# A change to a kernel

A Trainium2 kernel in raw Bass. Each change is traced through the code before it is run; then its result is given, and at the end why.

## The inputs

From the reference program:

~~~python
kernel_name = 'mk_cond_resid_d1_seqx_r4_1c5ae6'
~~~

The reference program's inputs, by name, type and shape:

~~~text
x: float32 [128, 64, 256]
cond_1024: float32 [128, 256]
L0_cond_w_q: float32 [256, 256]
L0_cond_b_q: float32 [256]
L0_cond_w_k: float32 [256, 256]
L0_cond_b_k: float32 [256]
L0_cond_w_v: float32 [256, 256]
L0_cond_b_v: float32 [256]
L0_cond_w_o: float32 [256, 256]
L0_cond_b_o: float32 [256]
L0_cond_w_f1: float32 [256, 1024]
L0_cond_b_f1: float32 [1024]
L0_cond_w_f2: float32 [1024, 256]
L0_cond_b_f2: float32 [256]
L0_cond_w_ada: float32 [256, 1536]
L0_cond_b_ada: float32 [1536]
~~~

## The kernel

This version passes the check below. Parts that the changes do not touch are left out, as marked.

~~~python
import math
from contextlib import ExitStack
import numpy as np
import concourse.bass as bass
# ... lines 5 to 10 stand in the diff
P = 128
EPS = 1e-7
EPS2 = 1e-14
LN_TINY = 1e-18
# ... lines 15 to 20 stand in the diff
def after(eng, sem, count):
    if isinstance(count, int) and count <= 0:
        return
    eng.wait_ge(sem, count)
def build(nc, x, cond, w_q, b_q, w_k, b_k, w_v, b_v, w_o, b_o, w_f1, b_f1, w_f2, b_f2, w_ada, b_ada, out):
    B, S, D = x.shape
    FF = w_f1.shape[1]
    H = 16
    HD = D // H
    C = D // P
    FC = FF // P
    TB = P // S
# ... lines 33 to 45 stand in the diff
        def ps(name, shape):
            return ctx.enter_context(nc.psum_tensor(name, shape, F32))
        def sem(name):
            return ctx.enter_context(nc.semaphore(name))
        mod_dram = nc.dram_tensor("mod_rows", (B, 6 * D), F32).ap()
# ... lines 51 to 53 left out
        at = [0]
# ... lines 55 to 57 left out
        w1 = scratch(C * FF).rearrange("p (c n) -> p c n", c=C)
        w1T = scratch(FC * D).rearrange("p (c n) -> p c n", c=FC)
        w2 = scratch(FC * D).rearrange("p (c n) -> p c n", c=FC)
        b1rep = scratch(FC * P).rearrange("p (c n) -> p c n", c=FC)
        wada = scratch(C * 6 * D).rearrange("p (c n) -> p c n", c=C)
        bada = scratch(6 * D)
        ada = scratch(6 * D)
        condr = scratch(D)
        condT = scratch(D).rearrange("p (c n) -> p c n", c=C)
        b1col = scratch(FC)
        b1row = scratch(P)[0:FC, :]
        wqkv = sb("wqkv", [P, C, 3 * D])
        wo = sb("wo", [P, C, D])
        wff = sb("wff", [P, C, 2 * D])
        w1b = sb("w1b", [P, C])
        bqkv = sb("bqkv", [P, 3 * D])
        bo = sb("bo", [P, D])
        b2 = sb("b2", [P, D])
# ... lines 76 to 81 stand in the diff
        mod = sb("mod", [P, 2, 2 * D])
        gate = sb("gate", [P, 2, D])
        lnx = sb("lnx", [P, D])
        t = sb("t", [P, D])
        tT = sb("tT", [P, 2, C, P])
# ... lines 87 to 90 left out
        ct = sb("ct", [P, 2])
        hs = sb("hs", [P, NF])
        lnh = sb("lnh", [P, NF])
        y0 = sb("y0", [P, NF])
        nw = sb("nw", [P, 4, NF])
# ... lines 96 to 108 stand in the diff
        junk = sb("junk", [P, 4, D], BF16)
        c_fac = sb("c_fac", [P, NF])
        c_lim = sb("c_lim", [P, 3])
        c_three = sb("c_three", [P, NF])
        c_mhalf = sb("c_mhalf", [P, 2])
        c_half = sb("c_half", [P, 2])
        c_one = sb("c_one", [P, 2])
# ... lines 116 to 126 stand in the diff
        ct2 = sb("ct2", [P, 2, 2])
        rh = sb("rh", [P, 2])
        rf = sb("rf", [P, 2])
        cf = sb("cf", [P, 2])
        parts = sb("parts", [P, 3, 2])
# ... lines 132 to 136 left out
        fst = sb("fst", [P, 3, 2])
        fin = sb("fin", [P, 11, 2])
        na = sb("na", [P, 2])
        th = sb("th", [P, 2])
        al2 = sb("al2", [P, 2])
# ... lines 142 to 157 stand in the diff
        w1T_psum = sem("w1T_psum"); w1T_made = sem("w1T_made"); b1rep_made = sem("b1rep_made")
        ffw_psum = sem("ffw_psum"); ffw_made = sem("ffw_made")
        zeros_set = sem("zeros_set")
        bn_done = sem("bn_done")
        vec_step = sem("vec_step"); vec_asks = sem("vec_asks"); act_answers = sem("act_answers")
        mod_in = [sem(f"mod_in{k}") for k in range(2)]
        gate_in = [sem(f"gate_in{k}") for k in range(2)]
        ln_half = sem("ln_half"); t_ready = sem("t_ready"); t_squared = sem("t_squared")
        rt_ready = sem("rt_ready"); ln_rows = sem("ln_rows"); ct_ready = sem("ct_ready")
        tT_psum = sem("tT_psum"); tT_ready = sem("tT_ready")
# ... lines 168 to 174 stand in the diff
        oT_psum = sem("oT_psum"); oT_ready = sem("oT_ready")
        z_psum = sem("z_psum"); z_ready = sem("z_ready"); zg_ready = sem("zg_ready")
        xg_summed = sem("xg_summed"); z_squared = sem("z_squared"); zg_squared = sem("zg_squared")
        stats_kept = sem("stats_kept")
        factors_made = sem("factors_made")
# ... lines 180 to 183 left out
        ct2_ready = sem("ct2_ready"); t2T_psum = sem("t2T_psum"); t2T_ready = sem("t2T_ready")
# ... lines 185 to 195 left out
        x_t = x.rearrange("(t b) s d -> (b s) t d", b=TB)
        out_t = out.rearrange("(t b) s d -> (b s) t d", b=TB)
        def bcast(vec, n):
            return vec.rearrange("(a n) -> a n", a=1).broadcast_to([P, n])
        def mod_rows(i, lo, hi, b):
            return mod_dram[bass.ds(TB * i + b, 1), lo:hi].broadcast_to([S, hi - lo])
        L_A, L_B, L_C, L_D, L_H, L_L = 0, 1, 2, 3, 4, 5
# ... lines 203 to 214 left out
        def count(n):
            return min(n, T) if isinstance(n, int) else n
        def run_tiles(eng, slot):
            run_slots(eng, slot, FIRST, T, T + L_L)
        def run_pairs(eng, slot):
            run_slots(eng, slot, FIRST2, HALF, HALF + M_C)
        def on(h, off, lag, items=T):
            return not isinstance(h, int) or 0 <= 2 * h + off - lag < items
        def on2(h, off, lag):
            return on(h, off, lag, HALF)
        block = ctx.enter_context(nc.Block())
        @block.sync
        def _(sp):
            sp.dma_start(condr, cond[:, :]).then_inc(cond_in, 16)
# ... lines 229 to 236 left out
            def slot(h, off):
                if on(h, off, L_A):
                    i, k = 2 * h + off, off % 2
                    after(sp, t_ready, i - 1)
                    for b in range(TB):
                        sp.dma_start(mod[S * b:S * b + S, k, 0:2 * D], mod_rows(i, 0, 2 * D, b)).then_inc(mod_in[k], 16)
                if on(h, off, L_H):
                    i, k = 2 * h + off - L_H, (off - L_H) % 2
                    after(sp, zg_ready, i - 1)
                    for b in range(TB):
                        sp.dma_start(gate[S * b:S * b + S, k, :], mod_rows(i, 2 * D, 3 * D, b)).then_inc(gate_in[k], 16)
            run_tiles(sp, slot)
            def slot2(h, off):
                if on2(h, off, M_A):
                    i = 2 * h + off - M_A
                    after(sp, t2_ready, 2 * i)
                    for j in range(2):
                        for b in range(TB):
                            sp.dma_start(mod[S * b:S * b + S, j, :], mod_rows(2 * i + j, 3 * D, 5 * D, b)).then_inc(mod2_in[j], 16)
                if on2(h, off, M_B):
                    i = 2 * h + off - M_B
                    after(sp, fg_ready, 2 * i)
                    for j in range(2):
                        for b in range(TB):
                            sp.dma_start(gate[S * b:S * b + S, j, :], mod_rows(2 * i + j, 5 * D, 6 * D, b)).then_inc(gate2_in[j], 16)
                if on2(h, off, M_C):
                    i = 2 * h + off - M_C
                    sp.wait_ge(out_ready, 2 * i + 2)
                    sp.dma_start(out_t[:, bass.ds(2 * i, 2), :], x_all[:, bass.ds(2 * i, 2), :]).then_inc(out_stored, 16)
            sp.wait_ge(t_ready, T)
            sp.wait_ge(zg_ready, T)
            run_pairs(sp, slot2)
            sp.wait_ge(out_stored, 16 * HALF)
        @block.gpsimd
        def _(pool):
            pool.memset(ident[:, :], 0.0).then_inc(ident_made, 1)
# ... lines 273 to 283 stand in the diff
            pool.memset(c_half[:, :], 0.5)
            pool.memset(c_one[:, :], 1.0)
# ... lines 286 to 295 stand in the diff
            def token_root(i, k):
                pool.wait_ge(t_squared, i + 1)
                after(pool, ct_ready, i - 1)
                pool.tensor_tensor(rt[:, k:k + 1], ss_t[:, k:k + 1], c_mhalf[:, 0:1], ALU.pow).then_inc(rt_ready, 1)
            def head_roots(i):
# ... lines 301 to 305 left out
                pool.tensor_tensor(nw[:, 1, :], nw[:, 0, :], hs[:, :], ALU.mult).then_inc(newton, 1)
                pool.wait_ge(newton, 4 * i + 2)
                pool.tensor_tensor(nw[:, 2, :], nw[:, 1, :], c_three[:, :], ALU.subtract).then_inc(newton, 1)
                pool.wait_ge(newton, 4 * i + 3)
                pool.tensor_tensor(nw[:, 3, :], nw[:, 2, :], y0[:, :], ALU.mult).then_inc(newton, 1)
# ... lines 311 to 322 stand in the diff
                    keep_stats(2 * h + off - L_L)
                if on(h, off, L_D):
                    head_roots(2 * h + off - L_D)
            run_tiles(pool, slot)
            def token_roots2(i, k):
# ... lines 328 to 334 left out
            def output_factors(i):
# ... lines 336 to 362 left out
                pool.tensor_tensor(parts[:, 0, :], arrays[:, XX1, bass.ds(2 * i, 2)], y2, ALU.mult).then_inc(parts_ready, 1)
                pool.tensor_tensor(parts[:, 1, :], c1, y2, ALU.add).then_inc(parts_ready, 1)
                pool.tensor_tensor(parts[:, 2, :], arrays[:, OMX1, bass.ds(2 * i, 2)], kap, ALU.mult).then_inc(parts_ready, 1)
            def add_x(i, j):
                n = 2 * i + j
                pool.wait_ge(yo_ready, n + 1)
                xt = x_all[:, bass.ds(n, 1), :].rearrange("p a d -> p (a d)")
# ... lines 370 to 383 left out
        def _(act):
            act.dma_start(w1, w_f1.rearrange("(c p) n -> p c n", p=P)).then_inc(w1_in, 16)
            act.dma_start(w2, w_f2.rearrange("(c p) n -> p c n", p=P)).then_inc(w2_in, 16)
            act.dma_start(b1row, b_f1.rearrange("(c n) -> c n", n=P)).then_inc(b1_in, 16)
            for k, (w, b) in enumerate(((w_q, b_q), (w_k, b_k), (w_v, b_v))):
                act.dma_start(wqkv[:, :, k * D:k * D + D], w.rearrange("(c p) n -> p c n", p=P)).then_inc(wqkv_in, 16)
                act.dma_start(bqkv[:, k * D:k * D + D], bcast(b, D)).then_inc(wqkv_in, 16)
            for k in range(FC // 2):
                act.wait_ge(w1T_psum, k + 1)
                act.activation(w1T[:, 2 * k:2 * k + 2, :].rearrange("p c n -> p (c n)"),
                               s_bank[2 + k % 2][:, :], ACT.Copy).then_inc(w1T_made, 1)
            def rsq():
# ... lines 396 to 400 left out
                act.activation(row(W2_), row(W1_), ACT.Exp, scale=-0.5).then_inc(act_answers, 1)
            def elementwise(f, src, dst):
                asked[0] += 1
                act.wait_ge(vec_asks, asked[0])
                act.activation(row(dst), row(src), f).then_inc(act_answers, 1)
            asked, rsqs = [0], [0]
            act.wait_ge(consts_made, 1)
            act.preload_act_table_set("natural_log_exp_and_others")
# ... lines 409 to 418 stand in the diff
                act.activation(oT[:, :, :].rearrange("p c n -> p (c n)"), p_oz[:, 0:D], ACT.Copy).then_inc(oT_ready, 1)
# ... lines 420 to 426 stand in the diff
                act.activation(usq[:, :], u[:, :], ACT.Square).then_inc(u_squared, 1)
            def square_t(i, k):
                act.wait_ge(t_ready, i + 1)
                after(act, rt_ready, i - 1)
                after(act, t_squared, i)
                act.activation(junk[:, 0, :], t[:, :], ACT.Square, accum_out=ss_t[:, k:k + 1]).then_inc(t_squared, 1)
            def inverse_norms(i):
# ... lines 434 to 438 left out
                act.activation(y0[:, :], lnh[:, :], ACT.Exp, scale=-0.5).then_inc(y0_ready, 1)
            def square_z(i):
                act.wait_ge(z_ready, i + 1)
                after(act, stats_kept, i)
                after(act, z_squared, i)
                act.activation(junk[:, 1, :], z[:, :], ACT.Square, accum_out=st[:, 0:1]).then_inc(z_squared, 1)
                act.wait_ge(zg_ready, i + 1)
                after(act, zg_squared, i)
                act.activation(junk[:, 2, :], g_all[:, bass.ds(i, 1), :].rearrange("p a d -> p (a d)"),
                               ACT.Square, accum_out=st[:, 3:4]).then_inc(zg_squared, 1)
# ... lines 449 to 461 stand in the diff
                if on(h, off, L_L):
                    evac_oT(2 * h + off - L_L)
                if on(h, off, L_B):
                    evac_tT(2 * h + off - L_B, (off - L_B) % 2)
                if on(h, off, L_D):
                    square_u(2 * h + off - L_D)
                if on(h, off, L_A):
                    square_t(2 * h + off - L_A, (off - L_A) % 2)
                if on(h, off, L_D):
                    inverse_norms(2 * h + off - L_D)
                if on(h, off, L_L):
# ... lines 473 to 478 stand in the diff
            elementwise(ACT.Tanh, W7, W8)
            act.preload_act_table_set("natural_log_exp_and_others")
            rsq()
            elementwise(ACT.Ln, W7, W8)
            rsq()
            def scale_x(i, j):
                n = 2 * i + j
                after(act, x1_ready, n - 1)
                act.activation(xa[:, j, :], x_all[:, bass.ds(n, 1), :].rearrange("p a d -> p (a d)"), ACT.Copy,
                               scale=arrays[:, ALPHA, bass.ds(n, 1)]).then_inc(xa_ready, 1)
            def square_t2(i, j, k):
                n = 2 * i + j
                act.wait_ge(t2_ready, n + 1)
                after(act, rt2_ready, i)
                after(act, t2_squared, n - 1)
                act.activation(junk2[:, 0, j, :], t2[:, k, j, :], ACT.Square, accum_out=ss2[:, j:j + 1]).then_inc(t2_squared, 1)
# ... lines 495 to 501 stand in the diff
                after(act, parts_ready, 3 * i)
                after(act, ff_squared, n - 1)
                act.activation(junk2[:, 1, j, :], ff[:, j, :], ACT.Square, accum_out=fst[:, 0, j:j + 1]).then_inc(ff_squared, 1)
            def square_fg(i, j):
                n = 2 * i + j
                act.wait_ge(fg_ready, n + 1)
                after(act, fg_squared, n - 1)
                act.activation(junk2[:, 2, j, :], fg[:, j, :], ACT.Square, accum_out=fst[:, 1, j:j + 1]).then_inc(fg_squared, 1)
# ... lines 510 to 513 left out
            def scale_x1(i, j):
# ... lines 515 to 517 left out
                act.activation(xo[:, j, :], g_all[:, bass.ds(n, 1), :].rearrange("p a d -> p (a d)"), ACT.Copy,
                               scale=al2[:, j:j + 1]).then_inc(xo_ready, 1)
# ... lines 520 to 538 left out
            act.wait_ge(factors_made, 1)
            run_pairs(act, slot2)
        @block.tensor
        def _(pe):
# ... lines 543 to 551 stand in the diff
                for m in range(4):
                    fc, c = 2 * k + m // 2, m % 2
                    mm = pe.transpose(s_bank[2 + k % 2][:, m * P:m * P + P], w1[:, c, fc * P:fc * P + P], ident[:, :])
                mm.then_inc(w1T_psum, 1)
            pe.wait_ge(wada_in, 16)
            pe.wait_ge(condT_made, 1)
            for n, bank in enumerate((p_qkv[:, 0:512], p_qkv[:, 512:1024], p_oz[:, :])):
                for c in range(C):
                    mm = pe.matmul(bank, condT[:, c, :], wada[:, c, n * 512:n * 512 + 512], start=c == 0, stop=c == C - 1)
            mm.then_inc(ada_psum, 1)
            pe.wait_ge(w1T_made, FC // 2)
            pe.wait_ge(w2_in, 16)
            pe.wait_ge(b1rep_made, 2)
            pe.wait_ge(ada_made, 3)
            def inner_sum(dst, lhs, rhs):
                for fc in range(FC):
                    mm = pe.matmul(dst, lhs(fc), rhs(fc), start=fc == 0, stop=fc == FC - 1)
                return mm
            for m in range(C):
# ... lines 571 to 619 stand in the diff
                pe.wait_ge(tT_ready, i + 1)
                after(pe, u_ready, i)
                for lo, hi in ((0, 2 * D), (2 * D, 3 * D)):
                    for c in range(C):
# ... lines 624 to 644 stand in the diff
                if on(h, off, L_C):
                    qkv(2 * h + off - L_C, (off - L_C) % 2)
                if on(h, off, L_H):
                    attend(2 * h + off - L_H, (off - L_H) % 2)
            run_tiles(pe, slot)
            def transpose_t2(i, k):
# ... lines 651 to 657 stand in the diff
                after(pe, f1_ready, 2 * (i - 1))
                after(pe, hh_ready, i - 1)
                bank = (p_qkv, p_s)[k]
                for c in range(C):
                    pe.matmul(bank[:, 512 * j:512 * j + 512], t2T[:, k, j, c, :], wff[:, c, :], start=c == 0, stop=c == C - 1)
                for c in range(C):
                    mm = pe.matmul(s_bank[2 + k][:, j:j + 1], t2T[:, k, j, c, :], w1b[:, c:c + 1], start=c == 0, stop=c == C - 1)
                mm.then_inc(ff_psum, 1)
# ... lines 666 to 668 left out
                    transpose_t2(i, k)
                    for j in range(2):
                        inner(i, j, k)
            pe.wait_ge(factors_made, 1)
# ... lines 673 to 681 stand in the diff
            dve.wait_ge(bada_in, 16)
            for n, bank in enumerate((p_qkv[:, 0:512], p_qkv[:, 512:1024], p_oz[:, :])):
                dve.tensor_tensor(ada[:, n * 512:n * 512 + 512], bank, bada[:, n * 512:n * 512 + 512], ALU.add).then_inc(ada_made, 1)
            dve.wait_ge(ada_made, 3)
# ... lines 686 to 688 left out
            for k in range(8):
                dve.wait_ge(x_in[k], 16)
                with dve.Fori(n * k, n * k + n) as i:
                    dve.bn_stats(bn[:, bass.ds(i, 1), :].rearrange("p a n -> p (a n)"),
                                 x_all[:, bass.ds(i, 1), :].rearrange("p a d -> p (a d)")).then_inc(bn_done, 1)
            dve.wait_ge(ffw_psum, 1)
# ... lines 695 to 703 stand in the diff
                steps[0] += 1
                dve.wait_ge(vec_step, steps[0])
            def tt(dst, a, b, f):
                step(dve.tensor_tensor(row(dst), row(a), row(b), f))
# ... lines 708 to 723 left out
            def log_map_factor(dst, xx):
# ... lines 725 to 729 left out
                step(dve.reciprocal(row(W6), row(W6)))
# ... lines 731 to 741 left out
                tt(W10, W10, W8, ALU.subtract)
# ... lines 743 to 751 left out
            part = lambda k: bn[:, :, k]
            add = lambda dst, a, b, f: step(dve.tensor_tensor(row(dst), a, b, f))
            add(MEAN, part(1), part(4), ALU.add)
            ts(MEAN, MEAN, 0.5, ALU.mult)
            add(W0, part(1), part(4), ALU.subtract)
            add(W1_, part(2), part(5), ALU.add)
# ... lines 758 to 760 left out
            tt(W1_, MEAN, MEAN, ALU.mult)
            stt(XX, W1_, float(D), W0, ALU.mult, ALU.add)
            ts(OMX, XX, -1.0, ALU.mult, 1.0, ALU.add)
            log_map_factor(W12, XX)
# ... lines 765 to 771 stand in the diff
            def modulate(i, k, half):
                dve.wait_ge(mod_in[k], 32 * half + 32)
                after(dve, t_ready, i)
                dve.scalar_tensor_tensor(out=lnx[:, :], in0=tile_of(x_all, i), scalar=arrays[:, MEAN, bass.ds(i, 1)],
                                         in1=mod[:, k, D:2 * D], op0=ALU.subtract, op1=ALU.mult).then_inc(ln_half, 1)
# ... lines 777 to 779 left out
                dve.scalar_tensor_tensor(out=t[:, :], in0=lnx[:, :], scalar=arrays[:, R1, bass.ds(i, 1)],
                                         in1=mod[:, k, 0:D], op0=ALU.mult, op1=ALU.add).then_inc(t_ready, 1)
            def project(i, k):
                dve.wait_ge(rt_ready, i + 1)
                after(dve, u_ready, i - 1)
                dve.tensor_scalar(ct[:, k:k + 1], rt[:, k:k + 1], AM, 1.0, ALU.mult, ALU.min).then_inc(ct_ready, 1)
# ... lines 786 to 792 stand in the diff
            def sum_squares(i):
                dve.wait_ge(u_squared, i + 1)
                after(dve, roots_ready, i)
                dve.tensor_reduce(hs[:, 0:3 * H], usq[:, :].rearrange("p (a d) -> p a d", d=HD), AX.X, ALU.add).then_inc(heads_summed, 1)
                dve.wait_ge(heads_summed, i + 1)
# ... lines 798 to 810 stand in the diff
                after(dve, zg_ready, i)
                dve.tensor_tensor(z[:, :], p_oz[:, 0:D], bo[:, :], ALU.add).then_inc(z_ready, 1)
                dve.wait_ge(z_ready, i + 1)
                dve.wait_ge(gate_in[k], 32 * half + 32)
                after(dve, stats_kept, i)
                dve.scalar_tensor_tensor(out=tile_of(g_all, i), in0=z[:, :], scalar=1.0, in1=gate[:, k, :],
                                         op0=ALU.mult, op1=ALU.mult, accum_out=st[:, 1:2]).then_inc(zg_ready, 1)
                dve.wait_ge(zg_ready, i + 1)
# ... lines 819 to 846 stand in the diff
                    project(2 * h + off - L_D, (off - L_D) % 2)
                if on(h, off, L_A):
                    modulate(2 * h + off - L_A, (off - L_A) % 2, h + (off - L_A) // 2)
                if on(h, off, L_D):
                    sum_squares(2 * h + off - L_D)
                if on(h, off, L_L):
                    gate_z(2 * h + off - L_L, (off - L_L) % 2, h + (off - L_L) // 2)
                if on(h, off, L_D):
                    scale_heads(2 * h + off - L_D, (off - L_D) % 2)
# ... lines 856 to 860 left out
            ts(W4, W4, AM, ALU.mult, 1.0, ALU.min)
# ... lines 862 to 876 left out
            step(dve.reciprocal(row(W12), row(W12)))
# ... lines 878 to 883 left out
            step(dve.scalar_tensor_tensor(out=row(W10), in0=sm(3), scalar=1.0 / D, in1=row(W10), op0=ALU.mult, op1=ALU.subtract))
            tt(W11, W9, MEAN, ALU.mult)
            step(dve.scalar_tensor_tensor(out=row(W11), in0=sm(2), scalar=1.0 / D, in1=row(W11), op0=ALU.mult, op1=ALU.subtract))
# ... lines 887 to 908 left out
            def first_sum(i, j):
# ... lines 910 to 912 left out
                dve.scalar_tensor_tensor(out=g, in0=g, scalar=arrays[:, BETA, bass.ds(n, 1)], in1=xa[:, j, :],
                                         op0=ALU.mult, op1=ALU.add).then_inc(x1_ready, 1)
            def modulate2(i, j, k):
# ... lines 916 to 919 left out
                dve.scalar_tensor_tensor(out=lnx[:, :], in0=tile_of(g_all, n), scalar=arrays[:, MEAN1, bass.ds(n, 1)],
                                         in1=mod[:, j, D:2 * D], op0=ALU.subtract, op1=ALU.mult).then_inc(ln2_half, 1)
# ... lines 922 to 925 left out
                dve.scalar_tensor_tensor(out=t2[:, k, j, :], in0=lnx[:, :], scalar=arrays[:, R2, bass.ds(n, 1)],
                                         in1=mod[:, j, 0:D], op0=ALU.mult, op1=ALU.add).then_inc(t2_ready, 1)
            def inner_square(i, k):
                bank, tw = (p_qkv, p_s)[k], s_bank[2 + k]
                for j in range(2):
# ... lines 931 to 934 left out
                    dve.scalar_tensor_tensor(out=junk2[:, 3, j, :], in0=bank[:, 512 * j + D:512 * j + 2 * D], scalar=1.0,
                                             in1=t2[:, k, j, :], op0=ALU.mult, op1=ALU.mult,
# ... lines 937 to 939 left out
                dve.tensor_scalar(ct2[:, k, :], rt2[:, :], AM, 1.0, ALU.mult, ALU.min).then_inc(ct2_ready, 1)
# ... lines 941 to 950 left out
                dve.tensor_scalar(hh[:, 1, :], hh[:, 2, :], bb[:, 0:1], None, ALU.add).then_inc(hh_ready, 1)
            def inner_factors(i, k):
# ... lines 953 to 955 left out
                dve.tensor_scalar(ch[:, :], rh[:, :], AM, 1.0, ALU.mult, ALU.min).then_inc(ch_ready, 1)
                dve.wait_ge(ch_ready, i + 1)
                dve.tensor_tensor(ca[:, :], ch[:, :], ct2[:, k, :], ALU.mult).then_inc(ca_ready, 1)
            def mlp_output(i, j, k):
# ... lines 960 to 962 left out
                dve.scalar_tensor_tensor(out=f1[:, j, :], in0=(p_qkv, p_s)[k][:, 512 * j:512 * j + D], scalar=ca[:, j:j + 1],
# ... lines 964 to 967 left out
                dve.scalar_tensor_tensor(out=ff[:, j, :], in0=b12[:, :], scalar=ch[:, j:j + 1], in1=f1[:, j, :],
# ... lines 969 to 974 left out
                dve.tensor_tensor(fg[:, j, :], ff[:, j, :], gate[:, j, :], ALU.mult).then_inc(fg_ready, 1)
                dve.wait_ge(fg_ready, n + 1)
                after(dve, parts_ready, 3 * i)
                dve.scalar_tensor_tensor(out=junk[:, j, :], in0=tile_of(g_all, n), scalar=1.0, in1=fg[:, j, :],
                                         op0=ALU.mult, op1=ALU.mult, accum_out=fst[:, 2, j:j + 1]).then_inc(xf_summed, 1)
            def output_clip(i):
                dve.wait_ge(rf_ready, i + 1)
                after(dve, parts_ready, 3 * i)
                dve.tensor_scalar(cf[:, :], rf[:, :], AM, 1.0, ALU.mult, ALU.min).then_inc(cf_ready, 1)
            def sum_factors(i):
# ... lines 985 to 992 left out
                dve.reciprocal(den[:, 2, :], den[:, 1, :]).then_inc(den_step, 1)
# ... lines 994 to 998 left out
            def second_sum(i, j):
# ... lines 1000 to 1003 left out
                dve.scalar_tensor_tensor(out=yo[:, j, :], in0=fg[:, j, :], scalar=be2[:, j:j + 1], in1=xo[:, j, :],
# ... lines 1005 to 1040 left out
~~~

## The check

Each version is built for the chip and then run in the instruction-level simulator with its race detector on. The run must end, and the outputs must be finite and agree with the reference within bounds. A version can fail by a data race, a semaphore race, a deadlock, NaN or inf, wrong values, a read of memory that it has not written, or a refusal by the build. The simulator fills memory that was never written with NaN and refuses most reads of bytes that still belong to an earlier tile.

## Change 1, to the kernel above

~~~diff
--- before.py
+++ after.py
@@ -5,6 +5,7 @@
 from concourse import mybir
 F32 = mybir.dt.float32
 BF16 = mybir.dt.bfloat16
+F16 = mybir.dt.float16
 ALU = mybir.AluOpType
 ACT = mybir.ActivationFunctionType
 AX = mybir.AxisListType
@@ -15,6 +16,7 @@
 LN_EPS = 1e-6
 MAX_ARG = float(np.float32(1.0 - 1e-5))
 AM = 0.5 * math.log((1 + MAX_ARG) / (1 - MAX_ARG))
+QK_UP = 64.0
 SERIES_BELOW = 0.25
 def _beta(a, b):
     return math.exp(math.lgamma(a) + math.lgamma(b) - math.lgamma(a + b))
@@ -33,13 +35,11 @@
     T = B // TB
     HALF = T // 2
     RATIO = _beta(HD / 2, 0.5) / _beta(D / 2, 0.5)
+    G = H // 2
     VW = HD + 1
     NF = 3 * H + 3
     SCALE = 1.0 / math.sqrt(HD)
     assert TB == 2 and C == 2 and H == 16 and HD == 16
-    def head_of(o):
-        j, c, p = o // 4, o // 2 % 2, o % 2
-        return 8 * c + 2 * j + p
     with ExitStack() as ctx:
         def sb(name, shape, dt=F32):
             return ctx.enter_context(nc.sbuf_tensor(name, shape, dt))
@@ -76,6 +76,7 @@
         b12 = sb("b12", [P, D])
         bb = sb("bb", [P, 1])
         ident = sb("ident", [P, P])
+        ident16 = sb("ident16", [P, P], F16)
         bn = sb("bn", [P, T, 6])
         arrays = sb("arrays", [P, 26, T])
         stats = sb("stats", [P, T, 4])
@@ -96,13 +97,13 @@
         roots = sb("roots", [P, NF])
         rlim = sb("rlim", [P, 3])
         fac = sb("fac", [P, 3 * H])
-        qz = sb("qz", [P, 2, D])
-        kk = sb("kk", [P, D])
-        v = sb("v", [P, 2, H, VW])
-        qkT = sb("qkT", [P, 6, P])
-        pT = sb("pT", [P, H, P])
-        rden = sb("rden", [P, H])
-        o = sb("o", [P, D])
+        qk = sb("qk", [P, 2 * D])
+        qk4 = sb("qk4", [P, 2, H, 4, HD], F16)
+        v = sb("v", [P, 2, H, TB, VW])
+        qkT = sb("qkT", [P, 2, G, P], F16)
+        pT = sb("pT", [P, 2, G, S])
+        rden = sb("rden", [S, H, TB])
+        o = sb("o", [S, TB, H, HD])
         oT = sb("oT", [P, C, P])
         z = sb("z", [P, D])
         st = sb("st", [P, 4])
@@ -116,11 +117,13 @@
         c_two = sb("c_two", [P, 2])
         c_eps2 = sb("c_eps2", [P, 2])
         c_tiny = sb("c_tiny", [P, 1])
-        pT_flat = pT[:, :, :].rearrange("p h n -> p (h n)")
-        f1, ff, fg, xo = (pT_flat[:, 2 * D * n:2 * D * n + 2 * D].rearrange("p (j d) -> p j d", j=2) for n in range(4))
+        f1, ff = (pT[:, n, :, :].rearrange("p g n -> p (g n)").rearrange("p (j d) -> p j d", j=2) for n in range(2))
+        fg = qk[:, :].rearrange("p (j d) -> p j d", j=2)
+        xo = u[:, 0:2 * D].rearrange("p (j d) -> p j d", j=2)
         yo = usq[:, 0:2 * D].rearrange("p (j d) -> p j d", j=2)
         xa = sb("xa", [P, 2, D])
-        t2 = sb("t2", [P, 2, 2, D])
+        t2 = qkT[:, :, :, :].rearrange("p a g n -> p (a g n)").bitcast(F32).rearrange(
+            "p (k j d) -> p k j d", k=2, j=2)
         t2T = sb("t2T", [P, 2, 2, C, P])
         ss2 = sb("ss2", [P, 2])
         rt2 = sb("rt2", [P, 2])
@@ -142,16 +145,18 @@
         be2 = sb("be2", [P, 2])
         junk2 = wqkv[:, :, :].rearrange("p c n -> p (c n)")[:, 0:4 * D].bitcast(BF16).rearrange(
             "p (a j d) -> p a j d", a=4, j=2)
-        p_to = ps("p_to", [P, 512])
+        p_t = ps("p_t", [P, 512])
+        p_o = ps("p_o", [P, 1024])
         p_oz = ps("p_oz", [P, 512])
         p_qkv = ps("p_qkv", [P, 1024])
-        p_s = ps("p_s", [P, 2048])
-        s_bank = [p_s[:, 512 * n:512 * n + 512] for n in range(4)]
+        p_s = ps("p_s", [P, 1024])
+        s_bank = [p_s[:, 0:512], p_s[:, 512:1024], p_o[:, 0:512], p_o[:, 512:1024]]
+        p_qkT = p_s[:, :].bitcast(F16).rearrange("p (a g n) -> p a g n", a=2, g=G)
         cond_in = sem("cond_in"); wada_in = sem("wada_in"); bada_in = sem("bada_in")
         w1_in = sem("w1_in"); w2_in = sem("w2_in"); b1_in = sem("b1_in")
         wqkv_in = sem("wqkv_in"); rows_in = sem("rows_in")
         x_in = [sem(f"x_in{k}") for k in range(8)]
-        ident_made = sem("ident_made"); consts_made = sem("consts_made")
+        ident_made = sem("ident_made"); ident16_made = sem("ident16_made"); consts_made = sem("consts_made")
         condT_psum = sem("condT_psum"); condT_made = sem("condT_made")
         ada_psum = sem("ada_psum"); ada_made = sem("ada_made"); ada_plus = sem("ada_plus")
         ada_stored = sem("ada_stored")
@@ -168,7 +173,7 @@
         qkv_psum = sem("qkv_psum"); u_ready = sem("u_ready"); u_squared = sem("u_squared")
         heads_summed = sem("heads_summed"); rows_summed = sem("rows_summed"); roots_ready = sem("roots_ready"); rlim_ready = sem("rlim_ready")
         ln_taken = sem("ln_taken"); y0_ready = sem("y0_ready"); newton = sem("newton"); fac_ready = sem("fac_ready")
-        qk_ready = sem("qk_ready"); v_ready = sem("v_ready")
+        qk_ready = sem("qk_ready"); high_ready = sem("high_ready"); low_ready = sem("low_ready"); again_ready = sem("again_ready"); v_ready = sem("v_ready")
         qkT_psum = sem("qkT_psum"); qkT_ready = sem("qkT_ready")
         s_psum = sem("s_psum"); p_ready = sem("p_ready")
         o_psum = sem("o_psum"); rden_ready = sem("rden_ready"); o_ready = sem("o_ready")
@@ -273,11 +278,11 @@
             pool.wait_ge(ident_made, 1)
             pool.affine_select(out=ident[:, :], in_=ident[:, :], compare_op=ALU.not_equal, fill=1.0,
                                base=0, pattern=[[-1, P]], channel_multiplier=1).then_inc(ident_made, 1)
-            pool.memset(c_fac[:, 0:2 * H], -0.5 * AM)
+            pool.memset(c_fac[:, 0:2 * H], -0.5 * AM * QK_UP)
             pool.memset(c_fac[:, 2 * H:3 * H], -0.5 * AM / RATIO)
-            pool.memset(c_fac[:, 3 * H:3 * H + 2], -0.5 * AM * RATIO)
+            pool.memset(c_fac[:, 3 * H:3 * H + 2], -0.5 * AM * RATIO * QK_UP)
             pool.memset(c_fac[:, 3 * H + 2:NF], -0.5 * AM)
-            pool.memset(c_lim[:, 0:2], RATIO)
+            pool.memset(c_lim[:, 0:2], RATIO * QK_UP)
             pool.memset(c_lim[:, 2:3], 1.0)
             pool.memset(c_three[:, :], 3.0)
             pool.memset(c_mhalf[:, :], -0.5)
@@ -286,10 +291,10 @@
             pool.memset(c_two[:, :], 2.0)
             pool.memset(c_eps2[:, :], EPS2)
             pool.memset(c_tiny[:, :], LN_TINY).then_inc(consts_made, 1)
-            pool.memset(qz[:, :, :], 0.0)
-            pool.memset(pT[:, :, :], 0.0)
-            pool.memset(v[:, :, :, :], 1.0).then_inc(zeros_set, 1)
             pool.wait_ge(consts_made, 1)
+            for n, (b, c, value) in enumerate(((0, 0, 1.0), (0, 1, 0.0), (1, 0, 0.0), (1, 1, 1.0))):
+                after(pool, zeros_set, n)
+                pool.memset(v[S * b:S * b + S, :, :, c, :], value).then_inc(zeros_set, 1)
             pool.dma_start(wo[:, :, :], w_o.rearrange("(c p) n -> p c n", p=P)).then_inc(rows_in, 16)
             pool.dma_start(bo[:, :], bcast(b_o, D)).then_inc(rows_in, 16)
             pool.dma_start(b2[:, :], bcast(b_f2, D)).then_inc(rows_in, 16)
@@ -311,12 +316,21 @@
                 pool.wait_ge(newton, 4 * i + 4)
                 after(pool, fac_ready, i)
                 pool.tensor_tensor(roots[:, :], nw[:, 3, :], c_fac[:, :], ALU.mult).then_inc(roots_ready, 1)
+            def low_parts(i):
+                pool.wait_ge(high_ready, i + 1)
+                pool.wait_ge(qk_ready, 2 * i + 2)
+                after(pool, qkT_psum, i)
+                low = bass.AP(qk4[:, :, :, :, :].tensor, 2 * HD, [[8 * H * HD, P], [4 * H * HD - HD, 2], [4 * HD, H], [1, HD]])
+                pool.tensor_tensor(low, qk[:, :].rearrange("p (a h d) -> p a h d", a=2, d=HD), qk4[:, :, :, 0, :],
+                                   ALU.subtract).then_inc(low_ready, 1)
             def keep_stats(i):
                 pool.wait_ge(z_squared, i + 1)
                 pool.wait_ge(zg_squared, i + 1)
                 pool.wait_ge(xg_summed, i + 1)
                 pool.tensor_copy(stats[:, bass.ds(i, 1), :].rearrange("p a n -> p (a n)"), st[:, :]).then_inc(stats_kept, 1)
             def slot(h, off):
+                if on(h, off, L_H):
+                    low_parts(2 * h + off - L_H)
                 if on(h, off, L_C):
                     token_root(2 * h + off - L_C, (off - L_C) % 2)
                 if on(h, off, L_L):
@@ -409,10 +423,16 @@
             rsq()
             elementwise(ACT.Ln, W7, W8)
             rsq()
+            def high_parts(i):
+                act.wait_ge(qk_ready, 2 * i + 2)
+                after(act, qkT_psum, i)
+                after(act, low_ready, i)
+                after(act, again_ready, 2 * i)
+                act.activation(qk4[:, :, :, 0, :], qk[:, :].rearrange("p (a h d) -> p a h d", a=2, d=HD), ACT.Copy).then_inc(high_ready, 1)
             def evac_qkT(i):
                 act.wait_ge(qkT_psum, i + 1)
                 after(act, s_psum, i)
-                act.activation(qkT[:, :, :].rearrange("p a n -> p (a n)"), p_s[:, 0:6 * P], ACT.Copy).then_inc(qkT_ready, 1)
+                act.activation(qkT[:, :, :, :].rearrange("p a g n -> p (a g n)"), p_s[:, :].bitcast(F16), ACT.Copy).then_inc(qkT_ready, 1)
             def evac_oT(i):
                 act.wait_ge(oT_psum, i + 1)
                 after(act, z_psum, i)
@@ -420,7 +440,7 @@
             def evac_tT(i, k):
                 act.wait_ge(tT_psum, i + 1)
                 after(act, qkv_psum, i - 1)
-                act.activation(tT[:, k, :, :].rearrange("p c n -> p (c n)"), p_to[:, 0:D], ACT.Copy).then_inc(tT_ready, 1)
+                act.activation(tT[:, k, :, :].rearrange("p c n -> p (c n)"), p_t[:, 0:D], ACT.Copy).then_inc(tT_ready, 1)
             def square_u(i):
                 act.wait_ge(u_ready, i + 1)
                 after(act, heads_summed, i)
@@ -449,13 +469,8 @@
             def exp_scores(i):
                 act.wait_ge(s_psum, i + 1)
                 after(act, o_psum, i)
-                act.wait_ge(zeros_set, 1)
-                for b in range(TB):
-                    half = slice(S * b, S * b + S)
-                    act.activation(pT[half, :, half].rearrange("p (j o) q -> p j o q", j=4),
-                                   p_s[half, :].rearrange("p (j n) -> p j n", j=4)[:, :, 0:4 * S].rearrange(
-                                       "p j (o q) -> p j o q", q=S),
-                                   ACT.Exp, scale=SCALE).then_inc(p_ready, 1)
+                act.activation(pT[:, :, :, :].rearrange("p e g n -> p (e g n)"), p_s[:, :],
+                               ACT.Exp, scale=SCALE / (QK_UP * QK_UP)).then_inc(p_ready, 1)
             def slot(h, off):
                 if on(h, off, L_H):
                     evac_qkT(2 * h + off - L_H)
@@ -473,6 +488,8 @@
                     square_z(2 * h + off - L_L)
                 if on(h, off, L_H):
                     exp_scores(2 * h + off - L_H)
+                if on(h, off, L_D):
+                    high_parts(2 * h + off - L_D)
             run_tiles(act, slot)
             rsq()
             rsq()
@@ -495,7 +512,7 @@
             def evac_t2T(i, k):
                 act.wait_ge(t2T_psum, i + 1)
                 after(act, ff_psum, 2 * (i - 1))
-                act.activation(t2T[:, k, :, :, :].rearrange("p j c n -> p (j c n)"), p_to[:, :], ACT.Copy).then_inc(t2T_ready, 1)
+                act.activation(t2T[:, k, :, :, :].rearrange("p j c n -> p (j c n)"), p_t[:, :], ACT.Copy).then_inc(t2T_ready, 1)
             def square_ff(i, j):
                 n = 2 * i + j
                 act.wait_ge(ff_ready, n + 1)
@@ -543,9 +560,9 @@
             pe.wait_ge(ident_made, 2)
             pe.wait_ge(cond_in, 16)
             for c in range(C):
-                pe.transpose(p_to[:, c * P:c * P + P], condr[:, c * P:c * P + P], ident[:, :])
+                pe.transpose(p_t[:, c * P:c * P + P], condr[:, c * P:c * P + P], ident[:, :])
             pe.wait_ge(b1_in, 16)
-            pe.transpose(p_to[:, D:D + FC], b1row, ident[0:FC, 0:FC]).then_inc(condT_psum, 1)
+            pe.transpose(p_t[:, D:D + FC], b1row, ident[0:FC, 0:FC]).then_inc(condT_psum, 1)
             pe.wait_ge(w1_in, 16)
             for k in range(FC // 2):
                 after(pe, w1T_made, k - 1)
@@ -571,49 +588,52 @@
                 w1Tm = lambda fc: w1T[:, fc, m * P:m * P + P]
                 inner_sum(p_s[:, m * 512:m * 512 + D], w1Tm, lambda fc: w2[:, fc, :])
                 inner_sum(s_bank[2 + m][:, 0:D], w1Tm, lambda fc: w1T[:, fc, :])
-                inner_sum(p_to[:, m:m + 1], w1Tm, lambda fc: b1col[:, fc:fc + 1])
+                inner_sum(p_t[:, m:m + 1], w1Tm, lambda fc: b1col[:, fc:fc + 1])
             inner_sum(p_oz[:, 0:D], lambda fc: b1rep[:, fc, :], lambda fc: w2[:, fc, :])
-            inner_sum(p_to[:, 2:3], lambda fc: b1rep[:, fc, :], lambda fc: b1col[:, fc:fc + 1]).then_inc(ffw_psum, 1)
+            inner_sum(p_t[:, 2:3], lambda fc: b1rep[:, fc, :], lambda fc: b1col[:, fc:fc + 1]).then_inc(ffw_psum, 1)
             pe.wait_ge(ffw_made, 1)
             pe.wait_ge(wqkv_in, 96)
             pe.wait_ge(rows_in, 48)
-            pe.wait_ge(zeros_set, 1)
+            pe.wait_ge(zeros_set, 4)
+            pe.wait_ge(ident16_made, 1)
             def transpose_t(i):
                 pe.wait_ge(t_ready, i + 1)
                 after(pe, tT_ready, i)
-                after(pe, o_ready, i + L_B - L_L + 1)
                 for c in range(C):
-                    mm = pe.transpose(p_to[:, c * P:c * P + P], t[:, c * P:c * P + P], ident[:, :])
+                    mm = pe.transpose(p_t[:, c * P:c * P + P], t[:, c * P:c * P + P], ident[:, :])
                 mm.then_inc(tT_psum, 1)
             def transpose_qk(i):
-                pe.wait_ge(qk_ready, 2 * i + 2)
-                after(pe, p_ready, 2 * i)
+                pe.wait_ge(again_ready, 2 * i + 2)
+                after(pe, p_ready, i)
+                for a in range(2):
+                    for g in range(G):
+                        mm = pe.transpose(p_qkT[:, a, g, :], qk4[:, a, 2 * g:2 * g + 2, :, :].rearrange("p h r d -> p (h r d)"),
+                                          ident16[:, :])
+                mm.then_inc(qkT_psum, 1)
+            def output_waits(i):
+                pe.wait_ge(o_ready, 2 * i + 2)
+                after(pe, z_ready, i)
+            def transpose_o(i):
                 for c in range(C):
-                    pe.transpose(p_s[:, c * P:c * P + P], kk[:, c * P:c * P + P], ident[:, :])
-                for m in range(4):
-                    mm = pe.transpose(p_s[:, (2 + m) * P:(3 + m) * P], qz[:, m // 2, (m % 2) * P:(m % 2) * P + P], ident[:, :])
-                mm.then_inc(qkT_psum, 1)
-            def transpose_o(i):
-                pe.wait_ge(o_ready, i + 1)
-                after(pe, z_ready, i)
-                for c in range(C):
-                    mm = pe.transpose(p_oz[:, c * P:c * P + P], o[:, c * P:c * P + P], ident[:, :])
+                    for b in range(TB):
+                        mm = pe.transpose(p_oz[:, c * P + b * S:c * P + b * S + S],
+                                          o[:, b, c * G:c * G + G, :].rearrange("p h d -> p (h d)"), ident[0:S, 0:S])
                 mm.then_inc(oT_psum, 1)
             def project_o(i):
                 pe.wait_ge(oT_ready, i + 1)
                 for c in range(C):
                     mm = pe.matmul(p_oz[:, 0:D], oT[:, c, :], wo[:, c, :], start=c == 0, stop=c == C - 1)
                 mm.then_inc(z_psum, 1)
+            def scores_wait(i):
+                pe.wait_ge(qkT_ready, i + 1)
             def scores(i):
-                pe.wait_ge(qkT_ready, i + 1)
-                for j in range(4):
-                    g = slice(32 * j, 32 * j + 32)
-                    for c in range(C):
+                for g in range(G):
+                    for e in range(2):
+                        rows = slice(64 * e, 64 * e + 64)
                         for b in range(TB):
                             tok = slice(S * b, S * b + S)
-                            col = j * 512 + c * 128
-                            q2 = qkT[g, 2:6, :].rearrange("p (l c) n -> p l c n", c=C)[:, :, c, tok]
-                            mm = pe.matmul(p_s[tok, col:col + 2 * S], qkT[g, c, tok], q2, start=True, stop=True,
+                            col = 512 * e + S * g
+                            mm = pe.matmul(p_s[tok, col:col + S], qkT[rows, 1, g, tok], qkT[rows, 0, g, tok], start=True, stop=True,
                                            skip_group_check=True)
                 mm.then_inc(s_psum, 1)
             def qkv(i, k):
@@ -624,21 +644,26 @@
                         mm = pe.matmul(p_qkv[:, lo:hi], tT[:, k, c, :], wqkv[:, c, lo:hi], start=c == 0, stop=c == C - 1)
                 mm.then_inc(qkv_psum, 1)
             def attend(i, k):
-                pe.wait_ge(p_ready, 2 * i + 2)
-                pe.wait_ge(v_ready, i + 1)
-                after(pe, o_ready, i)
-                after(pe, tT_ready, count(i + L_H - L_B + 1))
+                pe.wait_ge(p_ready, i + 1)
+                pe.wait_ge(v_ready, 2 * i + 2)
+                after(pe, o_ready, 2 * i)
                 for n in range(H):
-                    hd = head_of(n)
-                    mm = pe.matmul(p_to[:, hd * VW:hd * VW + VW], pT[:, n, :], v[:, k, hd, :], start=True, stop=True)
+                    col = 512 * (n // G) + n % G * TB * VW
+                    mm = pe.matmul(p_o[0:S, col:col + TB * VW], pT[:, n % 2, n // 2, :],
+                                   v[:, k, n, :, :].rearrange("p b n -> p (b n)"), start=True, stop=True)
                 mm.then_inc(o_psum, 1)
             def slot(h, off):
                 if on(h, off, L_H):
                     transpose_qk(2 * h + off - L_H)
+                if on(h, off, L_L):
+                    output_waits(2 * h + off - L_L)
                 if on(h, off, L_B):
                     transpose_t(2 * h + off - L_B)
                 if on(h, off, L_L):
                     transpose_o(2 * h + off - L_L)
+                if on(h, off, L_H):
+                    scores_wait(2 * h + off - L_H)
+                if on(h, off, L_L):
                     project_o(2 * h + off - L_L)
                 if on(h, off, L_H):
                     scores(2 * h + off - L_H)
@@ -651,7 +676,7 @@
                 pe.wait_ge(t2_ready, 2 * i + 2)
                 after(pe, t2T_ready, i)
                 for m in range(4):
-                    mm = pe.transpose(p_to[:, m * P:m * P + P], t2[:, k, m // 2, (m % 2) * P:(m % 2) * P + P], ident[:, :])
+                    mm = pe.transpose(p_t[:, m * P:m * P + P], t2[:, k, m // 2, (m % 2) * P:(m % 2) * P + P], ident[:, :])
                 mm.then_inc(t2T_psum, 1)
             def inner(i, j, k):
                 pe.wait_ge(t2T_ready, i + 1)
@@ -673,9 +698,11 @@
             run_pairs(pe, slot2)
         @block.vector
         def _(dve):
+            dve.wait_ge(ident_made, 2)
+            dve.tensor_copy(ident16[:, :], ident[:, :]).then_inc(ident16_made, 1)
             dve.wait_ge(condT_psum, 1)
-            dve.tensor_copy(condT.rearrange("p c n -> p (c n)"), p_to[:, 0:D]).then_inc(condT_made, 1)
-            dve.tensor_copy(b1col, p_to[:, D:D + FC]).then_inc(b1rep_made, 1)
+            dve.tensor_copy(condT.rearrange("p c n -> p (c n)"), p_t[:, 0:D]).then_inc(condT_made, 1)
+            dve.tensor_copy(b1col, p_t[:, D:D + FC]).then_inc(b1rep_made, 1)
             dve.wait_ge(b1rep_made, 1)
             dve.tensor_copy(b1rep, b1col.unsqueeze(2).broadcast_to([P, FC, P])).then_inc(b1rep_made, 1)
             dve.wait_ge(ada_psum, 1)
@@ -695,9 +722,9 @@
             for m in range(C):
                 dve.tensor_copy(wff[:, m, 0:D], p_s[:, m * 512:m * 512 + D])
                 dve.tensor_copy(wff[:, m, D:2 * D], s_bank[2 + m][:, 0:D])
-            dve.tensor_scalar(w1b[:, :], p_to[:, 0:C], 2.0, None, ALU.mult)
+            dve.tensor_scalar(w1b[:, :], p_t[:, 0:C], 2.0, None, ALU.mult)
             dve.tensor_copy(b12[:, :], p_oz[:, 0:D])
-            dve.tensor_copy(bb[:, :], p_to[:, 2:3]).then_inc(ffw_made, 1)
+            dve.tensor_copy(bb[:, :], p_t[:, 2:3]).then_inc(ffw_made, 1)
             steps, asks = [0], [0]
             def step(ins):
                 ins.then_inc(vec_step, 1)
@@ -765,7 +792,7 @@
             norm_factor(R1, W12, VAR)
             dve.wait_ge(wqkv_in, 96)
             dve.wait_ge(rows_in, 48)
-            dve.wait_ge(zeros_set, 1)
+            dve.wait_ge(zeros_set, 4)
             dve.wait_ge(ada_stored, 16)
             def tile_of(big, i):
                 return big[:, bass.ds(i, 1), :].rearrange("p a d -> p (a d)")
@@ -786,7 +813,7 @@
                 dve.wait_ge(qkv_psum, i + 1)
                 dve.wait_ge(ct_ready, i + 1)
                 after(dve, qk_ready, 2 * i)
-                after(dve, v_ready, i)
+                after(dve, v_ready, 2 * i)
                 after(dve, u_squared, i)
                 dve.scalar_tensor_tensor(out=u[:, :], in0=p_qkv[:, 0:3 * D], scalar=ct[:, k:k + 1],
                                          in1=bqkv[:, :], op0=ALU.mult, op1=ALU.add).then_inc(u_ready, 1)
@@ -798,13 +825,17 @@
                 dve.tensor_reduce(hs[:, 3 * H:NF], hs[:, 0:3 * H].rearrange("p (a h) -> p a h", h=H), AX.X, ALU.add).then_inc(rows_summed, 1)
             def normalise(i):
                 dve.wait_ge(o_psum, i + 1)
-                after(dve, o_ready, i)
-                oh = p_to[:, 0:H * VW].rearrange("p (h n) -> p h n", n=VW)
-                dve.reciprocal(rden[:, :].unsqueeze(2), oh[:, :, HD:VW]).then_inc(rden_ready, 1)
-                dve.wait_ge(rden_ready, i + 1)
+                after(dve, o_ready, 2 * i)
+                oh = p_o[0:S, :].rearrange("p (c n) -> p c n", c=2)[:, :, 0:G * TB * VW].rearrange(
+                    "p c (g b n) -> p c g b n", b=TB, n=VW)
+                for c in range(2):
+                    dve.reciprocal(rden[:, c * G:c * G + G, :], oh[:, c, :, :, HD]).then_inc(rden_ready, 1)
+                dve.wait_ge(rden_ready, 2 * i + 2)
                 after(dve, oT_psum, i)
-                dve.tensor_tensor(o[:, :].rearrange("p (h n) -> p h n", n=HD), oh[:, :, 0:HD],
-                                  rden[:, :].unsqueeze(2).broadcast_to([P, H, HD]), ALU.mult).then_inc(o_ready, 1)
+                for b in range(TB):
+                    dve.tensor_tensor(o[:, b, :, :].rearrange("p (c g) d -> p c g d", c=2), oh[:, :, :, b, 0:HD],
+                                      rden[:, :, b].rearrange("p (c g) -> p c g", c=2).unsqueeze(3).broadcast_to([S, 2, G, HD]),
+                                      ALU.mult).then_inc(o_ready, 1)
             def gate_z(i, k, half):
                 dve.wait_ge(z_psum, i + 1)
                 after(dve, z_squared, i)
@@ -819,28 +850,37 @@
                 after(dve, xg_summed, i)
                 dve.scalar_tensor_tensor(out=junk[:, 3, :], in0=tile_of(x_all, i), scalar=1.0, in1=tile_of(g_all, i),
                                          op0=ALU.mult, op1=ALU.mult, accum_out=st[:, 2:3]).then_inc(xg_summed, 1)
-            qz_out = bass.AP(qz[:, :, :].tensor, 0, [[2 * D, P], [32, 8], [D + 16, 2], [1, 16]])
             def scale_heads(i, k):
                 dve.wait_ge(roots_ready, i + 1)
                 after(dve, fac_ready, i)
                 dve.tensor_tensor(rlim[:, :], roots[:, 3 * H:NF], c_lim[:, :], ALU.min).then_inc(rlim_ready, 1)
                 dve.wait_ge(rlim_ready, i + 1)
                 after(dve, qk_ready, 2 * i)
-                after(dve, v_ready, i)
+                after(dve, v_ready, 2 * i)
                 dve.tensor_tensor(fac[:, :].rearrange("p (a h) -> p a h", a=3),
                                   roots[:, 0:3 * H].rearrange("p (a h) -> p a h", a=3),
                                   rlim[:, :].unsqueeze(2).broadcast_to([P, 3, H]), ALU.min).then_inc(fac_ready, 1)
                 dve.wait_ge(fac_ready, i + 1)
+                after(dve, low_ready, i)
+                for a in range(2):
+                    part = slice(a * D, a * D + D)
+                    dve.tensor_tensor(qk[:, part].rearrange("p (h d) -> p h d", d=HD), u[:, part].rearrange("p (h d) -> p h d", d=HD),
+                                      fac[:, a * H:a * H + H].unsqueeze(2).broadcast_to([P, H, HD]), ALU.mult).then_inc(qk_ready, 1)
+                after(dve, o_psum, i - 1)
+                for b in range(TB):
+                    own = slice(S * b, S * b + S)
+                    dve.tensor_tensor(v[own, k, :, b, 0:HD], u[own, 2 * D:3 * D].rearrange("p (h d) -> p h d", d=HD),
+                                      fac[own, 2 * H:3 * H].unsqueeze(2).broadcast_to([S, H, HD]), ALU.mult).then_inc(v_ready, 1)
+            def repeat_parts(i):
+                dve.wait_ge(high_ready, i + 1)
+                dve.wait_ge(low_ready, i + 1)
                 after(dve, qkT_psum, i)
-                dve.tensor_tensor(qz_out, u[:, 0:D].rearrange("p (g l d) -> p g l d", l=2, d=HD),
-                                  fac[:, 0:H].rearrange("p (g l) -> p g l", l=2).unsqueeze(3).broadcast_to([P, 8, 2, HD]),
-                                  ALU.mult).then_inc(qk_ready, 1)
-                dve.tensor_tensor(kk[:, :].rearrange("p (h d) -> p h d", d=HD), u[:, D:2 * D].rearrange("p (h d) -> p h d", d=HD),
-                                  fac[:, H:2 * H].unsqueeze(2).broadcast_to([P, H, HD]), ALU.mult).then_inc(qk_ready, 1)
-                after(dve, o_psum, i - 1)
-                dve.tensor_tensor(v[:, k, :, 0:HD], u[:, 2 * D:3 * D].rearrange("p (h d) -> p h d", d=HD),
-                                  fac[:, 2 * H:3 * H].unsqueeze(2).broadcast_to([P, H, HD]), ALU.mult).then_inc(v_ready, 1)
+                q4, k4 = (qk4[:, a, :, :, :].rearrange("p h (y z) d -> p h y z d", y=2) for a in range(2))
+                dve.tensor_copy(q4[:, :, :, 1, :], q4[:, :, :, 0, :]).then_inc(again_ready, 1)
+                dve.tensor_copy(k4[:, :, 1, :, :], k4[:, :, 0, :, :]).then_inc(again_ready, 1)
             def slot(h, off):
+                if on(h, off, L_H):
+                    repeat_parts(2 * h + off - L_H)
                 if on(h, off, L_L):
                     normalise(2 * h + off - L_L)
                 if on(h, off, L_D):
~~~

### Trace

**Step 1. The diff, in order.**
- F16, QK_UP = 64 and G = 8 are added. `head_of` goes, and `ident16` (F16) is new.
- `qz`/`kk` become `qk` and `qk4` (F16). `v` gains a TB axis. `qkT` is F16 [P,2,8,P], `pT` [P,2,8,64], and `rden` and `o` have 64 partitions.
- Phase-2 aliases: `f1`, `ff` on `pT`; `fg` on `qk`; `xo` on `u`; `t2` on `qkT`.
- PSUM: `p_to` splits into `p_t` and `p_o`, and `p_s` halves. `p_qkT` is an F16 view of `p_s`.
- Semaphores: `ident16_made`, `high_ready`, `low_ready` and `again_ready` are new. `zeros_set` reaches 4. `v_ready`, `o_ready` and `rden_ready` step by 2 per tile, `p_ready` by 1.
- Pool: constants, four memsets of `v`, `low_parts`. ACT: `high_parts`, whole-bank evacuation and exp. PE: new transposes, scores, attend and slot order. DVE: `ident16`, `normalise`, `scale_heads`, `repeat_parts`.

**Step 2. Space.** PSUM holds 512+1024+512+1024+1024 = 4096 fp32 = 16 KiB, exactly 8 banks. SBUF bytes per partition removed: 2048+1024+2176+3072+8192+64+1024+4096 = 21696. Added: 256+2048+4096+4352+4096+4096+128+2048 = 21120. The total shrinks, so no space question remains.

**Step 3. Do the four parts pair correctly?** `high_parts` writes r=0 for q and k. `low` starts at 2*HD = 32, which is r=2 of q. Its second `a` lies 1024-16 = 1008 further, at 1040 = 1024+16, which is r=1 of k. Its row step 8*16*16 = 2048 matches 2*16*4*16. `repeat_parts` copies q r0→r1 and r2→r3, giving q = [h,h,l,l]. For k it copies r0→r2 and r1→r3, giving [h,l,h,l]. The row-wise product is hh+hl+lh+ll, the full product.

**Step 4. The scaling by 64.** `c_fac[0:2H]`, `c_fac[3H:3H+2]` and `c_lim[0:2]` all gain QK_UP, so both sides of each `min` scale together. The v entries do not change. Exp uses `SCALE / (QK_UP * QK_UP)`, which cancels 64·64. The caps come from AM (about 6) and RATIO (about 4), so row norms stay in the low thousands, inside fp16. A low part is about 2^-11 of its value, and the factor 64 lifts it away from subnormals.

**Step 5. F16 transpose legality.** Input, identity and output are all F16. The PSUM page of the Trainium skill says that a transpose writes the input dtype uncast, and that 2-byte elements go in word pairs. Each run here is 128 long, with unit step and an even start, so each element lands at its own address. Sixteen runs of 128 fill all 2048 slots of `p_s`, so the full-width evacuation reads nothing unwritten. Each `a` occupies 2 KiB, one bank. ScalarE may read any dtype from PSUM.

**Step 6. Scores.** Head 2g+e has its 64 rows at 64e. The output is `p_s[tok, 512*e + 64*g : +64]`, with last column 512+448+64 = 1024. Could two row tiles meet in one bank? Row tile e=0 writes only bank 0 and e=1 only bank 1, while b selects column tiles over different partitions. Every matmul starts and stops its own region and nothing accumulates, so bit clearing does no harm.

**Step 7. Attend and cross-batch terms.** `pT` keeps keys on partitions (b,k) and holds no zeros any more. The mask now lies in `v`: (0,0)=1, (0,1)=0, (1,0)=0, (1,1)=1. Data overwrite only `v[own,k,:,b,0:HD]`, so the denominator column stays 1 for own rows and 0 for the others. Columns are 512*(n//8)+34*(n%8), ending at 272 within a bank. `normalise` reads `(g b n)` in that same layout with head c*8+g. Both reciprocals are awaited by `rden_ready` 2i+2. `o[:, b, 8c:8c+8, :]` transposes [64,128] into columns cP+64b, so the feature order is natural and matches `wo`. `ident[0:S,0:S]` fits 64 input rows.

**Step 8. Hazards on `qk` and `qk4`.** Tile i: does `scale_heads(i)` overwrite `qk` while it is read? It waits `low_ready` i, and `low_parts(i-1)` had waited `high_ready` i, so both readers are done. `high_parts(i)` waits `qkT_psum` i, `low_ready` i and `again_ready` 2i, which covers every reader of r0. `low_parts(i)` waits `high_ready` i+1, which carries `again_ready` 2i with it, and also `qkT_psum` i. `repeat_parts(i)` waits high, low and `qkT_psum` i. PE waits `again_ready` 2i+2. For i=0 the zero counts are skipped by `after`, and nothing precedes them.

**Step 9. `v`, `fac`, `u`, `o`.** `v` slot k at tile i was last read by attend(i-2), and `o_psum` i-1 covers it. `project` waits `v_ready` 2i before rewriting `u`; `fac` does likewise. `o` is rewritten after `oT_psum` i, `rden` after `o_ready` 2i. PE needs `v_ready` 2i+2 and `o_ready` 2i+2, matching two increments per tile.

**Step 10. PSUM reuse.** `p_s`: transpose_qk(i) waits `p_ready` i, meaning exp(i-1). Scores follow `qkT_ready` i+1. Between them PE writes only `p_t` and `p_oz`. `p_o`: attend waits `o_ready` 2i. `p_t`: transpose_t waits `tT_ready` i, and attend no longer shares that bank, so the removed cross waits guard nothing. In setup, `s_bank[2+m]` lies in `p_o` and is drained before `ffw_made`.

**Step 11. Deadlock, slot s.** Lags are 0..5.
- End of slot s-1: Pool head_roots(s-4) → DVE scale_heads(s-4) → ACT high_parts(s-4).
- Slot s: Pool low_parts(s-4) → DVE repeat_parts → PE transpose_qk → ACT evac_qkT.
- PE output_waits(s-5) needs normalise(s-5), second on DVE, which needs attend(s-5) from slot s-1.
- PE transpose_o → ACT evac_oT → project_o → DVE gate_z → ACT square_z. PE scores(s-4) → ACT exp → attend.
- DVE project(s-3) needs qkv(s-3) from slot s-1, while PE qkv(s-2) needs that project, already ahead of gate_z.
- ACT inverse_norms(s-3) precedes square_z, and head_roots follows keep_stats, which needs only gate_z and square_z.
- high_parts(s-3), last on ACT, needs low_parts(s-4) and transpose_qk(s-4), both first in their slots.

Every edge points forward. At s=4, low_parts(0) has its producers in slot 3. In the final slots `on` drops the same tiles on all engines. The body of `run_slots` is left out.

**Step 12. Phase-2 aliases.** `t2`: 4096 bytes = 1024 fp32 = 2·2·256. `f1`/`ff` are 512 fp32 each, and `fg` is 512. The last reads of `qkT`, `pT`, `qk` and `u` precede `o_psum` T or `again_ready` 2T, which DVE reaches through normalise and PE's chain before phase 2. ACT writes `xo` only after `factors_made`. `u`'s declaration is left out, but `square_u` and `project` use it at 3*D width, so 0:2D fits.

**Step 13. Setup.** `ident16` is copied after `ident_made` 2, and PE waits `ident16_made`. The four memsets need only Pool's own increments. The removed ACT wait on `zeros_set` belonged to the `pT` zeros, which are gone.

**Step 14. Weighing.** No fault was found. The riskiest access is `low_parts` writing its hand-built pattern while DVE, ACT and PE share `qk4`; `pool.wait_ge(high_ready, i + 1)` with `after(pool, qkT_psum, i)` closes it. Remaining doubt lies in the unseen loop driver and in builder rules for mixed F16 operands. The forecast is a pass.

Verdict before the run: it passes the check (chance of passing: 87 in 100).

### Result

The version passed the check.

## Why change 1 passed

A near version failed with a data race:

~~~text
RaceCondition: Serialization hazard (Pool instruction with Q7 core 4 writing SBUF partitions 64-79 then Pool instruction with Q7 core 0 writing SBUF partitions 64-79): the earlier instruction is Pool instruction #20 and engine Pool is only synchronized with Pool instructions through #5 when the current instruction issues; two Q7 cores both reading, or both writing, the same 16 SBUF partitions at the same time can corrupt data and hang the Pool engine (seen on trn2 hardware). Make the Pool engine wait for the earlier instruction's completion before it issues the current one.
Earlier instruction:
[cut]
~~~

From that version to this one:

~~~diff
--- before.py
+++ after.py
@@ -292,9 +292,8 @@
             pool.memset(c_eps2[:, :], EPS2)
             pool.memset(c_tiny[:, :], LN_TINY).then_inc(consts_made, 1)
-            for b in range(TB):
-                own, other = slice(S * b, S * b + S), 1 - b
-                pool.memset(v[own, :, :, b, :], 1.0).then_inc(zeros_set, 1)
-                pool.memset(v[own, :, :, other, :], 0.0).then_inc(zeros_set, 1)
             pool.wait_ge(consts_made, 1)
+            for n, (b, c, value) in enumerate(((0, 0, 1.0), (0, 1, 0.0), (1, 0, 0.0), (1, 1, 1.0))):
+                after(pool, zeros_set, n)
+                pool.memset(v[S * b:S * b + S, :, :, c, :], value).then_inc(zeros_set, 1)
             pool.dma_start(wo[:, :, :], w_o.rearrange("(c p) n -> p c n", p=P)).then_inc(rows_in, 16)
             pool.dma_start(bo[:, :], bcast(b_o, D)).then_inc(rows_in, 16)
~~~

The place most easily broken is the initialisation of `v` on Pool. A memset over `v[S * b:S * b + S, ...]` with b = 1 starts at partition 64, so its Q7 core 0 writes partitions 64-79. A 128-partition memset from partition 0, such as those of the constants, writes 64-79 with core 4. Both map onto the same 16 partitions, and the GPSIMD page says that consecutive Pool instructions are not a barrier between cores. The message states the rule that decides the case: Pool must wait for the earlier instruction before it issues the later one.

In the near version the four memsets of `v` stood ahead of `pool.wait_ge(consts_made, 1)`. The message reports exactly this shape: core 4, then core 0, on 64-79, with Pool synchronized only through #5 while #20 is the earlier writer. Instruction #20 is likely one of the full-width constant memsets; the message prints no operand.

This version puts `pool.wait_ge(consts_made, 1)` first. The increment sits on the last constant memset, `c_tiny`, so the constants are done before any core map shifts. `after(pool, zeros_set, n)` then orders the four memsets among themselves. For n = 0 it emits nothing, and the `consts_made` wait covers that memset.

The trace in hindsight. The forecast was right, but the trace missed the risk that the near version's run exposes. Step 13 says "The four memsets need only Pool's own increments", which is true, yet it never asks which Q7 core writes partitions 64-79 and does not name the moved `consts_made` wait as the protection. Step 14 ranks `low_parts` as the riskiest access; that instruction spans all 128 partitions, so its cores keep the usual map.

The sums 21696 and 21120 bytes, the offset 1040 and the attend column end 272 recount correctly. Step 11 leaned on the left-out body of `run_slots`, step 12 on the left-out declaration of `u`, and step 4 estimated the norms. The pass settles those doubts for the simulator only; the chip is not run.

To carry over. When Pool gains a memset that starts at a partition other than 0, work out which Q7 core writes each group of 16 partitions in it and in earlier Pool instructions, and find the completion wait between any two whose cores differ.
